# Draining of the remaining output stores at the end of the sync queue's staging loop, in a raw-semaphore conditioned FFN kernel

A Trainium2 kernel in raw Bass, reviewed for correctness before it was run.

## The reference

~~~python
import numpy as np
import jax
import jax.numpy as jnp
def _softmax(x, axis=-1):
    return jax.nn.softmax(x, axis=axis)
def _gelu(x):
    return jax.nn.gelu(x, approximate=True)
def _silu(x):
    return jax.nn.silu(x)
def _sigmoid(x):
    return jax.nn.sigmoid(x)
def _layernorm(x, axis=-1, eps=1e-05):
    m = jnp.mean(x, axis=axis, keepdims=True)
    v = jnp.var(x, axis=axis, keepdims=True)
    return (x - m) / jnp.sqrt(v + eps)
def _scatter_add(tgt, idx, src, axis=0):
    return tgt.at[idx].add(src)
def _segment_sum(src, seg, n):
    return jax.ops.segment_sum(src, seg, n)
kernel_name = 'mk_adaln_ffn_d1_seqx_r2_b56b73'
def setup_inputs(seed: int=0):
    np.random.seed(seed)
    _w = jnp.asarray
    def _rec_inputs():
        import jax
        import jax.numpy as jnp
        _rk = jax.random.key(seed)
        x = -0.0003929 + 0.9999 * jax.random.normal(jax.random.fold_in(_rk, 1), (16, 512, 512), jnp.float32)
        _lenS = 512 - jax.random.randint(jax.random.fold_in(_rk, 7), (16,), 0, max(1, 512 // 4) + 1, jnp.int32)
        _lenS2 = 512 - jax.random.randint(jax.random.fold_in(_rk, 8), (16,), 0, max(1, 512 // 4) + 1, jnp.int32)
        fside_Bx1x1024x16_0 = 0.00222621 + 0.99962 * jax.random.normal(jax.random.fold_in(_rk, 11), (16, 1, 512, 16), jnp.float32)
        cond_1024 = -0.00745576 + 0.997402 * jax.random.normal(jax.random.fold_in(_rk, 12), (16, 512), jnp.float32)
        return (x, fside_Bx1x1024x16_0, cond_1024)
    x, fside_Bx1x1024x16_0, cond_1024 = _rec_inputs()
    def _L0_cond_setup():
        import jax, jax.numpy as jnp
        import numpy as np
        B, F_, IN, OUT, R = (32, 256, 512, 512, 16)
        key = jax.random.key(seed)
        ks = jax.random.split(key, 6)
        x = jax.random.normal(ks[0], (B, F_, IN), dtype=jnp.float32)
        u = jax.random.normal(ks[1], (B, 1, OUT, R), dtype=jnp.float32)
        v = jax.random.normal(ks[2], (B, 1, IN, R), dtype=jnp.float32)
        b = jax.random.normal(ks[3], (B, 1, OUT), dtype=jnp.float32)
        lim = 1.0 / np.sqrt(IN)
        W = jax.random.uniform(ks[4], (OUT, IN), minval=-lim, maxval=lim, dtype=jnp.float32)
        fc_bias = jax.random.uniform(ks[5], (OUT,), minval=-lim, maxval=lim, dtype=jnp.float32)
        return {'x': x, 'u': u, 'v': v, 'b': b, 'W': W, 'fc_bias': fc_bias}
    _L0_cond_all = _L0_cond_setup()
    _L0_cond_in = {k: v for k, v in _L0_cond_all.items() if k in ('W', 'fc_bias')}
    del _L0_cond_all
    def _L0_ffn_setup():
        import jax, jax.numpy as jnp
        import numpy as np
        N_BLOCKS = 16
        BLOCK = 128
        TOP_K = N_BLOCKS // 4
        key = jax.random.key(seed)
        ks = jax.random.split(key, 7)
        D, H = (512, 2048)
        s = lambda k, shape, scale: jax.random.normal(k, shape, dtype=jnp.float32) * scale
        return {'x': s(ks[0], (4, 2048, D), 1.0), 'w_router': s(ks[1], (D, N_BLOCKS), 0.03), 'b_router': s(ks[2], (N_BLOCKS,), 0.01), 'w1': s(ks[3], (H, D), 0.03), 'b1': s(ks[4], (H,), 0.01), 'w2': s(ks[5], (D, H), 0.03), 'b2': s(ks[6], (D,), 0.01)}
    _L0_ffn_all = _L0_ffn_setup()
    _L0_ffn_in = {k: v for k, v in _L0_ffn_all.items() if k in ('w_router', 'b_router', 'w1', 'b1', 'w2', 'b2')}
    del _L0_ffn_all
    return {'x': x, 'fside_Bx1x1024x16_0': fside_Bx1x1024x16_0, 'cond_1024': cond_1024, 'L0_cond_W': _L0_cond_in['W'], 'L0_cond_fc_bias': _L0_cond_in['fc_bias'], 'L0_ffn_w_router': _L0_ffn_in['w_router'], 'L0_ffn_b_router': _L0_ffn_in['b_router'], 'L0_ffn_w1': _L0_ffn_in['w1'], 'L0_ffn_b1': _L0_ffn_in['b1'], 'L0_ffn_w2': _L0_ffn_in['w2'], 'L0_ffn_b2': _L0_ffn_in['b2']}
def reference(x, fside_Bx1x1024x16_0, cond_1024, L0_cond_W, L0_cond_fc_bias, L0_ffn_w_router, L0_ffn_b_router, L0_ffn_w1, L0_ffn_b1, L0_ffn_w2, L0_ffn_b2):
    import jax
    import jax.numpy as jnp
    def _L0_cond_ref(x, u, v, b, W, fc_bias):
        import jax, jax.numpy as jnp
        import numpy as np
        B, F_, IN, OUT, R = (32, 256, 512, 512, 16)
        inch = x.shape[-1]
        r = v.shape[-1]
        z1 = jnp.einsum('bfi,bir->bfr', x, v[:, 0]) / inch
        z = jnp.einsum('bfr,bor->bfo', z1, u[:, 0]) / r
        y = jnp.einsum('bfi,oi->bfo', x, W) + fc_bias + z + b
        return jax.nn.gelu(y, approximate=False)
    def _L0_ffn_ref(x, w_router, b_router, w1, b1, w2, b2):
        import jax, jax.numpy as jnp
        import numpy as np
        N_BLOCKS = 16
        BLOCK = 128
        TOP_K = N_BLOCKS // 4
        orig_shape = x.shape
        D = orig_shape[-1]
        xf = x.reshape(-1, D)
        prob = jax.nn.softmax(xf @ w_router + b_router, axis=-1)
        _, idx = jax.lax.top_k(prob, TOP_K)
        mask = (idx[:, :, None] == jnp.arange(N_BLOCKS)[None, None, :]).any(axis=1)
        mask = mask.astype(x.dtype)
        w1b = w1.reshape(N_BLOCKS, BLOCK, D)
        b1b = b1.reshape(N_BLOCKS, BLOCK)
        w2b = jnp.transpose(w2.reshape(D, N_BLOCKS, BLOCK), (1, 2, 0))
        h = jax.nn.relu(jnp.einsum('nd,ebd->neb', xf, w1b) + b1b[None])
        y = jnp.einsum('neb,ebd,ne->nd', h, w2b, mask)
        y = y + b2[None, :]
        return y.reshape(orig_shape)
    x = x + _L0_ffn_ref(_L0_cond_ref(x, fside_Bx1x1024x16_0, fside_Bx1x1024x16_0, cond_1024[:, None, :], L0_cond_W, L0_cond_fc_bias), L0_ffn_w_router, L0_ffn_b_router, L0_ffn_w1, L0_ffn_b1, L0_ffn_w2, L0_ffn_b2)
    return x
_drawn_inputs = setup_inputs
def setup_inputs(seed=0):
    import zlib
    import numpy as np
    out = dict(_drawn_inputs(seed))
    spreads = {}
    factors = {'L0_ffn_b1': 8.0, 'L0_ffn_b2': 5.677}
    for name, (base, spread) in spreads.items():
        noise = np.random.default_rng([zlib.crc32(name.encode()), seed]).standard_normal(out[name].shape)
        drawn = base * np.exp(spread * noise) if base else spread * noise
        out[name] = jnp.asarray(drawn.astype(out[name].dtype))
    for name, factor in factors.items():
        out[name] = (out[name] * factor).astype(out[name].dtype)
    return out
~~~

## The kernel before

This version deadlocked:

~~~text
DeadlockException: Deadlock detected!
simulate(): machine quiescent with 5 timeline(s) still parked — deadlock:
  core 0 I-14120: parked on SemWait { wait: SyncWait { sync_type: semaphore, id: 97, ant_name: Some("barrier_Pool_Activation_PE_DVE_SP_release"), wait_mode: sem_ge_imm, wait_value: Some(1), wait_reg: None }, receive_overhead_ns: 4 }
  core 0 I-14122: parked on SemWait { wait: SyncWait { sync_type: semaphore, id: 97, ant_name: Some("barrier_Pool_Activation_PE_DVE_SP_release"), wait_mode: sem_ge_imm, wait_value: Some(1), wait_reg: None }, receive_overhead_ns: 12 }
  core 0 I-14124: parked on SemWait { wait: SyncWait { sync_type: semaphore, id: 97, ant_name: Some("barrier_Pool_Activation_PE_DVE_SP_release"), wait_mode: sem_ge_imm, wait_value: Some(1), wait_reg: None }, receive_overhead_ns: 11 }
  core 0 I-14128: parked on SemWait { wait: SyncWait { sync_type: semaphore, id: 96, ant_name: Some("barrier_Pool_Activation_PE_DVE_SP_gather"), wait_mode: sem_ge_imm, wait_value: Some(4), wait_reg: None }, receive_overhead_ns: 8 }
  core 0 I-659: parked on SemWait { wait: SyncWait { sync_type: semaphore, id: 111, ant_name: Some("s_st1"), wait_mode: sem_ge_imm, wait_value: Some(192), wait_reg: None }, receive_overhead_ns: 0 }
  Core 0: SP is stuck at I-659 (EventSemaphore, just after kernel.py:232): s_st1 (Sem111) is 176 and must be >= 192. Everything found on this core that adds to it has run; SP I-607 (DMACopy, kernel.py:232) is the last in program order.
[cut]
~~~

~~~python
from contextlib import ExitStack
import concourse.bass as bass
from concourse import mybir
P = 128
NT = 16
D = 512
NE = 16
KC = D // P
NTOK = 512
TOPK = 4
NSTAGE = 5
NBANK = 4
NHB = 3
ALU = mybir.AluOpType
ACT = mybir.ActivationFunctionType
AX = mybir.AxisListType
F32 = mybir.dt.float32
F32R = mybir.dt.float32r
BF16 = mybir.dt.bfloat16
LOWRANK_SCALE = 1.0 / (512 * 16)
KEEP = 3.3895313892515355e38
HI, LO = 0, 1
def tensor_order():
    out = [("we", 0, k) for k in range(KC)] + [("W", 0, c) for c in range(KC)]
    out += [("r", 0), ("lt", 0), ("f1", 0, 0), ("mt", 0), ("f1", 0, 1)]
    for t in range(NT):
        more = t + 1 < NT
        for e in range(12):
            out.append(("f1", t, e + 2))
            if more and 4 <= e + 2 <= 7:
                out.append(("we", t + 1, e - 2))
            out.append(("f2", t, e))
        if more:
            out += [("f1", t, 14), ("f1", t, 15)]
            out += [("W", t + 1, c) for c in range(KC)]
            out += [("f2", t, 12), ("r", t + 1), ("f2", t, 13), ("lt", t + 1), ("f2", t, 14),
                    ("f1", t + 1, 0), ("mt", t + 1), ("f2", t, 15), ("f1", t + 1, 1)]
        else:
            out += [("f1", t, 14), ("f2", t, 12), ("f1", t, 15), ("f2", t, 13), ("f2", t, 14), ("f2", t, 15)]
    return out
def side_order(order):
    out = [("F", 0)]
    for k in range(KC):
        out += [("xh", 0, k), ("we", 0, k)]
    out += [("wl", 0, k) for k in range(KC)] + [("xl", 0, k) for k in range(KC)] + [("const", 0), ("ws", 0)]
    for g in order:
        kind, t = g[0], g[1]
        if kind == "we":
            if t > 0:
                out += [g, ("wl", t, g[2])]
            continue
        if kind == "f2":
            if g[2] == 15:
                out.append(("y", t))
            continue
        if kind == "f1":
            e = g[2]
            if e == 0:
                continue
            if t == 0 and e + 1 < NE:
                out.append(("ws", e + 1))
            out.append(g)
            if t + 1 < NT:
                if e == 3:
                    out.append(("F", t + 1))
                if 8 <= e <= 11:
                    out += [("xh", t + 1, e - 8), ("xl", t + 1, e - 8)]
            if e != 15 or t + 1 == NT:
                out.append(("relu", t, e))
            continue
        out.append(g)
        if kind == "W" and g[2] == KC - 1 and t > 0:
            out.append(("relu", t - 1, 15))
        if kind == "r" and t == 0:
            out.append(("ws", 1))
        if kind == "mt":
            out += [("f1", t, 0), ("relu", t, 0)]
    return out
def stage_order(side):
    out = []
    for g in side:
        if g[0] == "F":
            out.append(g)
        elif g[0] == "we":
            out.append(g)
        elif g[0] == "xh" and g[1] > 0:
            out.append(g)
        elif g[0] == "ws":
            out += [("ws", g[1], 0), ("ws", g[1], 1)]
        elif g[0] == "y":
            out += [("y", g[1], c) for c in range(KC)]
    return out
def adaln_ffn(nc, xT, fT, condT, wT, fcT, wrT, br, w1T, b1T, w2T, b2T, outT):
    order = tensor_order()
    side = side_order(order)
    stage = stage_order(side)
    slot_of = {g: n for n, g in enumerate(stage)}
    banked = [g for g in order if g[0] != "f2"]
    bank_of = {g: n for n, g in enumerate(banked)}
    with ExitStack() as ctx:
        def sb(name, shape, dt):
            return ctx.enter_context(nc.sbuf_tensor(name, shape, dt))
        def sem(name):
            return ctx.enter_context(nc.semaphore(name))
        w1s = sb("w1s", [P, NE, 2, D], F32R)
        w2s = sb("w2s", [P, NE, 2, D], F32R)
        wls = sb("wls", [P, KC, 2, D], F32R)
        xs = sb("xs", [P, KC, 2, NTOK], F32R)
        gs = sb("gs", [P, KC, 2, NTOK], F32R)
        hs = sb("hs", [P, NHB, 2, NTOK], F32R)
        fa = sb("fa", [P, D], F32R)
        fb = sb("fb", [P, D], F32R)
        wrs = sb("wrs", [P, KC, 2 * NE], F32R)
        stg = sb("stg", [P, NSTAGE, D], F32)
        tv = sb("tv", [P, 2, NTOK], F32)
        tg = sb("tg", [P, 2, NTOK], F32)
        lgT = sb("lgT", [2 * NE, NTOK], F32)
        mrow = sb("mrow", [NE, NTOK], BF16)
        mflat = sb("mflat", [P, 4, NTOK], BF16)
        mbc = sb("mbc", [P, 2, NTOK], BF16)
        idb = sb("idb", [P, P], BF16)
        idf = sb("idf", [2 * NE, 2 * NE], F32)
        lgs = sb("lgs", [P, 4, NE], F32)
        fcb = sb("fcb", [P, KC], F32)
        cnd = sb("cnd", [P, NT, KC], F32)
        gbias = sb("gbias", [P, NT, KC], F32)
        b1c = sb("b1c", [P, NE], F32)
        b2c = sb("b2c", [P, KC], F32)
        brc = sb("brc", [2 * NE, 1], F32)
        wrf = sb("wrf", [P, KC, NE], F32)
        lmax = sb("lmax", [P, 4], F32)
        lsub = sb("lsub", [P, 4, NE], F32)
        lexp = sb("lexp", [P, 4, NE], F32)
        lsum = sb("lsum", [P, 4], F32)
        lrec = sb("lrec", [P, 4], F32)
        prob = sb("prob", [P, 4, NE + 4], F32)
        top = sb("top", [P, 4, 8], F32)
        rep = sb("rep", [P, 4, NE + 4], F32)
        keep = sb("keep", [P, 4, NE], BF16)
        yb = [ctx.enter_context(nc.psum_tensor(f"yb{c}", [P, NTOK], F32)) for c in range(KC)]
        wb = [ctx.enter_context(nc.psum_tensor(f"wb{c}", [P, NTOK], F32)) for c in range(NBANK)]
        msk = sb("msk", [P, 2], F32)
        s_x0 = [sem(f"s_x0{k}") for k in range(KC)]
        s_msk = sem("s_msk")
        s_ld = [sem(f"s_ld{n}") for n in range(NSTAGE)]
        s_st = [sem(f"s_st{n}") for n in range(NSTAGE)]
        s_cld = sem("s_cld")
        s_z = sem("s_z")
        s_bz = sem("s_bz")
        s_cst = sem("s_cst")
        s_gb = sem("s_gb")
        s_wrh = sem("s_wrh")
        s_wrl = sem("s_wrl")
        p_we, p_W, p_r, p_lt, p_mt = (sem(n) for n in ("p_we", "p_W", "p_r", "p_lt", "p_mt"))
        p_f1, p_f2, p_y = (sem(n) for n in ("p_f1", "p_f2", "p_y"))
        a_fh, a_wh, a_xh, a_sh = (sem(n) for n in ("a_fh", "a_wh", "a_xh", "a_sh"))
        a_gel, a_relu, a_exp, a_mrow = (sem(n) for n in ("a_gel", "a_relu", "a_exp", "a_mrow"))
        v_fl, v_wa, v_wl, v_xl, v_sl = (sem(n) for n in ("v_fl", "v_wa", "v_wl", "v_xl", "v_sl"))
        v_gh, v_gl, v_t, v_l, v_lg = (sem(n) for n in ("v_gh", "v_gl", "v_t", "v_l", "v_lg"))
        v_mx, v_sub, v_k, v_keep, v_y = (sem(n) for n in ("v_mx", "v_sub", "v_k", "v_keep", "v_y"))
        v_lgs = sem("v_lgs")
        g_bc = sem("g_bc")
        d_mask = sem("d_mask")
        def f2_done(t, e):
            if e == 15:
                return p_y, 4 * (t + 1)
            return p_f2, 15 * t + e + 1
        def bank_read(g):
            kind, t = g[0], g[1]
            if kind == "we":
                return v_wa, 4 * t + g[2] + 1
            if kind == "W":
                return a_gel, 4 * t + g[2] + 1
            if kind == "r":
                return v_lg, t + 1
            if kind == "lt":
                return v_lgs, t + 1
            if kind == "mt":
                return a_mrow, t + 1
            return v_t, 16 * t + g[2] + 1
        def stage_read(n):
            g = stage[n]
            kind, t = g[0], g[1]
            if kind == "F":
                return v_fl, 2 * (t + 1)
            if kind == "we":
                return v_wl, 4 * t + g[2] + 1
            if kind == "xh":
                return v_xl, 4 * t + g[2] + 1
            if kind == "ws":
                return v_sl, 2 * t + g[2] + 1
            return s_st[n % NSTAGE], 16 * len([m for m in range(n % NSTAGE, n + 1, NSTAGE) if stage[m][0] == "y"])
        def bank(g):
            return wb[bank_of[g] % NBANK]
        def piece(g):
            if g[:2] == ("xh", 0):
                return (tv, tg)[g[2] // 2][:, g[2] % 2, :]
            return stg[:, slot_of[g] % NSTAGE, :]
        def piece_in(g):
            if g[:2] == ("xh", 0):
                return s_x0[g[2]], 16
            n = slot_of[g]
            return s_ld[n % NSTAGE], 16 * (n // NSTAGE + 1)
        def waiter(eng):
            seen = {}
            def wait(pair):
                s, v = pair
                if v > 0 and seen.get(s.name, 0) < v:
                    seen[s.name] = v
                    eng.wait_ge(s, v)
            return wait
        block = ctx.enter_context(nc.Block())
        @block.sync
        def _(sp):
            wait = waiter(sp)
            def source(g):
                kind = g[0]
                if kind == "F":
                    return fT[g[1]]
                if kind == "we":
                    return wT[g[2]]
                if kind == "ws":
                    return (w1T, w2T)[g[2]][g[1]]
                return xT[g[1], g[2]]
            def load(n):
                if n >= NSTAGE:
                    wait(stage_read(n - NSTAGE))
                sp.dma_start(stg[:, n % NSTAGE, :], source(stage[n])).then_inc(s_ld[n % NSTAGE], 16)
            def store(n):
                _, t, c = stage[n]
                wait((v_y, 4 * t + c + 1))
                sp.dma_start(outT[t, c], stg[:, n % NSTAGE, :]).then_inc(s_st[n % NSTAGE], 16)
            for n in range(len(stage)):
                if n == KC + 1:
                    for dst, src in ((wrf[:, :, :], wrT), (fcb[:, :], fcT), (cnd[:, :, :], condT),
                                     (b1c[:, :], b1T), (b2c[:, :], b2T)):
                        sp.dma_start(dst, src).then_inc(s_cld, 16)
                    wait((s_bz, 1))
                    sp.dma_start(brc[0:NE, :], br).then_inc(s_cld, 16)
                if n >= NSTAGE and stage[n - NSTAGE][0] == "y":
                    store(n - NSTAGE)
                load(n)
                if 1 <= n <= KC:
                    sp.dma_start(piece(("xh", 0, n - 1)), xT[0, n - 1]).then_inc(s_x0[n - 1], 16)
            for n in range(len(stage) - KC, len(stage)):
                store(n)
            for n in range(NSTAGE):
                mine = len([m for m in range(n, len(stage), NSTAGE) if stage[m][0] == "y"])
                sp.wait_ge(s_st[n], 16 * mine)
        @block.gpsimd
        def _(pool):
            wait = waiter(pool)
            pool.memset(idb[:, :], 0.0).then_inc(s_z, 1)
            pool.memset(idf[:, :], 0.0).then_inc(s_z, 1)
            wait((s_z, 2))
            for m in (idb, idf):
                pool.affine_select(out=m[:, :], in_=m[:, :], compare_op=ALU.not_equal, fill=1.0, base=0,
                                   pattern=[[-1, m.shape[1]]], channel_multiplier=1).then_inc(s_cst, 1)
            for i in range(NT * NE):
                t, e = divmod(i, NE)
                wait((d_mask, 16 * (t + 1)))
                if i >= 2:
                    wait((v_t, i - 1))
                q = 32 * (e // 4)
                pool.partition_broadcast(mbc[:, i % 2, :], mflat[q:q + 1, e % 4, :]).then_inc(g_bc, 1)
        @block.scalar
        def _(act):
            wait = waiter(act)
            for g in side:
                kind, t = g[0], g[1]
                if kind == "const":
                    wait((s_cld, 96))
                    act.activation(wrs[:, :, 0:NE], wrf[:, :, :], ACT.Copy).then_inc(s_wrh, 1)
                elif kind == "F":
                    wait(piece_in(g))
                    wait((p_we, 4 * t))
                    act.activation(fb[:, :], piece(g), ACT.Copy).then_inc(a_fh, 1)
                elif kind == "we":
                    wait((v_wa, 4 * t + g[2] + 1))
                    wait((p_W, 4 * t))
                    act.activation(wls[:, g[2], HI, :], piece(g), ACT.Copy).then_inc(a_wh, 1)
                elif kind == "xh":
                    wait(piece_in(g))
                    wait((p_W, 4 * t))
                    act.activation(xs[:, g[2], HI, :], piece(g), ACT.Copy).then_inc(a_xh, 1)
                elif kind == "ws":
                    for j, w in enumerate((w1s, w2s)):
                        wait(piece_in(("ws", t, j)))
                        act.activation(w[:, t, HI, :], piece(("ws", t, j)), ACT.Copy).then_inc(a_sh, 1)
                elif kind == "W":
                    n = 4 * t + g[2]
                    wait((s_gb, 1))
                    wait((v_gl, n - 1))
                    wait((p_W, n + 1))
                    act.activation(tg[:, n % 2, :], bank(g)[:, :], ACT.Gelu,
                                   bias=gbias[:, t, g[2]:g[2] + 1]).then_inc(a_gel, 1)
                elif kind == "lt":
                    wait((v_sub, t + 1))
                    act.activation(lexp[:, :, :], lsub[:, :, :], ACT.Exp).then_inc(a_exp, 1)
                elif kind == "mt":
                    wait((p_mt, t + 1))
                    wait((d_mask, 16 * t))
                    act.activation(mrow[:, :], bank(g)[0:NE, :].bitcast(BF16)[:, 0:NTOK], ACT.Copy).then_inc(a_mrow, 1)
                    wait((g_bc, NE * t))
                    wait((a_mrow, t + 1))
                    act.dma_start(mflat[0:97:32, :, :], mrow[:, :]).then_inc(d_mask, 16)
                elif kind == "relu":
                    i = NE * t + g[2]
                    wait((v_t, i + 1))
                    if i >= NHB:
                        wait(f2_done(*divmod(i - NHB, NE)))
                    act.activation(hs[:, i % NHB, HI, :], tv[:, i % 2, :], ACT.Relu).then_inc(a_relu, 1)
        @block.vector
        def _(dve):
            wait = waiter(dve)
            chain = [0]
            def step(ins):
                chain[0] += 1
                ins.then_inc(v_k, 1)
                wait((v_k, chain[0]))
            dve.memset(brc[:, :], 0.0).then_inc(s_bz, 1)
            for q in range(4):
                dve.memset(msk[32 * q:32 * q + 32, 0:1], -1.0 if q % 2 else 0.0).then_inc(s_msk, 1)
                dve.memset(msk[32 * q:32 * q + 32, 1:2], -1.0 if q >= 2 else 0.0).then_inc(s_msk, 1)
            step(dve.memset(prob[:, :, :], -1.0))
            for g in side:
                kind, t = g[0], g[1]
                if kind == "const":
                    wait((s_cld, 96))
                    dve.tensor_tensor(gbias[:, :, :], cnd[:, :, :],
                                      fcb[:, :].unsqueeze(1).broadcast_to([P, NT, KC]), ALU.add).then_inc(s_gb, 1)
                    wait((s_wrh, 1))
                    dve.tensor_tensor(wrs[:, :, NE:2 * NE], wrf[:, :, :], wrs[:, :, 0:NE].bitcast(F32),
                                      ALU.subtract).then_inc(s_wrl, 1)
                elif kind == "F":
                    wait((s_msk, 8))
                    wait((a_fh, t + 1))
                    for j, dst in enumerate((fa, fb)):
                        dve.scalar_tensor_tensor(dst[:, :], fb[:, :].bitcast(F32), msk[:, j:j + 1], piece(g),
                                                 ALU.mult, ALU.add).then_inc(v_fl, 1)
                elif kind == "we":
                    n = 4 * t + g[2]
                    wait((p_we, n + 1))
                    wait(piece_in(g))
                    dve.scalar_tensor_tensor(piece(g), bank(g)[:, :], LOWRANK_SCALE, piece(g),
                                             ALU.mult, ALU.add).then_inc(v_wa, 1)
                elif kind == "wl":
                    wait((a_wh, 4 * t + g[2] + 1))
                    dve.tensor_tensor(wls[:, g[2], LO, :], piece(("we", t, g[2])), wls[:, g[2], HI, :].bitcast(F32),
                                      ALU.subtract).then_inc(v_wl, 1)
                elif kind == "xl":
                    wait((a_xh, 4 * t + g[2] + 1))
                    dve.tensor_tensor(xs[:, g[2], LO, :], piece(("xh", t, g[2])), xs[:, g[2], HI, :].bitcast(F32),
                                      ALU.subtract).then_inc(v_xl, 1)
                elif kind == "ws":
                    for j, w in enumerate((w1s, w2s)):
                        wait((a_sh, 2 * t + j + 1))
                        dve.tensor_tensor(w[:, t, LO, :], piece(("ws", t, j)), w[:, t, HI, :].bitcast(F32),
                                          ALU.subtract).then_inc(v_sl, 1)
                elif kind == "W":
                    n = 4 * t + g[2]
                    wait((a_gel, n + 1))
                    wait((p_f1, NE * t))
                    dve.tensor_copy(gs[:, g[2], HI, :], tg[:, n % 2, :]).then_inc(v_gh, 1)
                    wait((v_gh, n + 1))
                    dve.tensor_tensor(gs[:, g[2], LO, :], tg[:, n % 2, :], gs[:, g[2], HI, :].bitcast(F32),
                                      ALU.subtract).then_inc(v_gl, 1)
                elif kind == "r":
                    wait((p_r, t + 1))
                    dve.tensor_scalar(lgT[:, :], bank(g)[0:2 * NE, :], brc[:, 0:1], None, ALU.add).then_inc(v_lg, 1)
                elif kind == "lt":
                    halves = bank(g)[:, 0:8 * NE].rearrange("p (q h e) -> p q e h", q=4, h=2)
                    lg = lgs[:, :, :]
                    wait((p_lt, t + 1))
                    dve.tensor_reduce(lg, halves, AX.X, ALU.add).then_inc(v_lgs, 1)
                    wait((v_lgs, t + 1))
                    dve.tensor_reduce(lmax[:, :], lg, AX.X, ALU.max).then_inc(v_mx, 1)
                    wait((v_mx, t + 1))
                    dve.tensor_tensor(lsub[:, :, :], lg, lmax[:, :].unsqueeze(2).broadcast_to([P, 4, NE]),
                                      ALU.subtract).then_inc(v_sub, 1)
                    wait((a_exp, t + 1))
                    step(dve.tensor_reduce(lsum[:, :], lexp[:, :, :], AX.X, ALU.add))
                    step(dve.reciprocal(lrec[:, :], lsum[:, :]))
                    step(dve.tensor_tensor(prob[:, :, 0:NE], lexp[:, :, :],
                                           lrec[:, :].unsqueeze(2).broadcast_to([P, 4, NE]), ALU.mult))
                    for q in range(4):
                        last = dve.max(top[:, q, :], prob[:, q, 0:NE])
                        if q < 3:
                            chain[0] += 1
                            last.then_inc(v_k, 1)
                    step(last)
                    step(dve.memset(top[:, :, TOPK:8], -1.0))
                    for q in range(4):
                        last = dve.match_replace(rep[:, q, :], top[:, q, :], prob[:, q, :], -2.0)
                        if q < 3:
                            chain[0] += 1
                            last.then_inc(v_k, 1)
                    step(last)
                    dve.tensor_scalar(keep[:, :, :], rep[:, :, 0:NE], -1.5, KEEP,
                                      ALU.is_lt, ALU.mult).then_inc(v_keep, 1)
                elif kind == "f1":
                    i = NE * t + g[2]
                    wait((p_f1, i + 1))
                    wait((g_bc, i + 1))
                    wait((v_l, i - 1))
                    dve.scalar_tensor_tensor(tv[:, i % 2, :], bank(g)[:, :], b1c[:, g[2]:g[2] + 1],
                                             mbc[:, i % 2, :], ALU.add, ALU.min).then_inc(v_t, 1)
                elif kind == "relu":
                    i = NE * t + g[2]
                    wait((a_relu, i + 1))
                    dve.scalar_tensor_tensor(hs[:, i % NHB, LO, :], tv[:, i % 2, :], 0.0,
                                             hs[:, i % NHB, HI, :].bitcast(F32), ALU.max,
                                             ALU.subtract).then_inc(v_l, 1)
                elif kind == "y":
                    for c in range(KC):
                        src = piece(("y", t, c))
                        wait(piece_in(("y", t, c)))
                        wait((p_y, 4 * t + c + 1))
                        dve.scalar_tensor_tensor(src, yb[c][:, :], b2c[:, c:c + 1], src,
                                                 ALU.add, ALU.add).then_inc(v_y, 1)
        def first_layer1(pe, wait):
            outs = [bank(("W", 0, c)) for c in range(KC)]
            for a, b, w_in, x_in in ((HI, HI, a_wh, a_xh), (LO, HI, v_wl, a_xh)):
                for k in range(KC):
                    wait((w_in, k + 1))
                    wait((x_in, k + 1))
                    for c in range(KC):
                        if a == HI and k == 0:
                            wait(bank_read(banked[bank_of[("W", 0, c)] - NBANK]))
                        pe.matmul(outs[c][:, :], wls[:, k, a, c * P:(c + 1) * P], xs[:, k, b, :],
                                  start=(a == HI and k == 0), stop=False)
            wait((v_xl, KC))
            for c in range(KC):
                for k in range(KC):
                    last = pe.matmul(outs[c][:, :], wls[:, k, HI, c * P:(c + 1) * P], xs[:, k, LO, :],
                                     start=False, stop=(k == KC - 1))
                last.then_inc(p_W, 1)
        @block.tensor
        def _(pe):
            wait = waiter(pe)
            def split3(out, pairs):
                n = 3 * len(pairs)
                terms = [(w(HI), x(HI)) for w, x in pairs] + [(w(LO), x(HI)) for w, x in pairs]
                terms += [(w(HI), x(LO)) for w, x in pairs]
                for j, (w, x) in enumerate(terms):
                    last = pe.matmul(out, w, x, start=(j == 0), stop=(j == n - 1))
                return last
            for g in order:
                kind, t = g[0], g[1]
                if kind == "W" and t == 0:
                    if g[2] == 0:
                        first_layer1(pe, wait)
                    continue
                if kind != "f2":
                    n = bank_of[g]
                    if n >= NBANK:
                        wait(bank_read(banked[n - NBANK]))
                    out = bank(g)
                if kind == "we":
                    k = g[2]
                    wait((v_fl, 2 * (t + 1)))
                    pe.matmul(out[:, :], fa[:, k * P:(k + 1) * P], fb[:, :], start=True, stop=True).then_inc(p_we, 1)
                elif kind == "W":
                    c = g[2]
                    wait((v_wl, 4 * (t + 1)))
                    wait((v_xl, 4 * (t + 1)))
                    split3(out[:, :], [
                        (lambda h, k=k: wls[:, k, h, c * P:(c + 1) * P], lambda h, k=k: xs[:, k, h, :])
                        for k in range(KC)]).then_inc(p_W, 1)
                elif kind == "r":
                    wait((s_wrl, 1))
                    for j in range(2 * KC):
                        h, k = divmod(j, KC)
                        wait((v_gh if h == HI else v_gl, 4 * t + k + 1))
                        last = pe.matmul(out[0:2 * NE, :], wrs[:, k, :], gs[:, k, h, :],
                                         start=(j == 0), stop=(j == 2 * KC - 1))
                    last.then_inc(p_r, 1)
                elif kind == "lt":
                    wait((s_cst, 2))
                    wait((v_lg, t + 1))
                    for q in range(4):
                        last = pe.transpose(out[:, 2 * q * NE:2 * (q + 1) * NE], lgT[:, q * P:(q + 1) * P],
                                            idf[:, :])
                    last.then_inc(p_lt, 1)
                elif kind == "mt":
                    wait((v_keep, t + 1))
                    for q in range(4):
                        last = pe.transpose(out[0:NE, :].bitcast(BF16)[:, q * P:(q + 1) * P], keep[:, q, :],
                                            idb[:, :])
                    last.then_inc(p_mt, 1)
                elif kind == "f1":
                    e = g[2]
                    wait((v_gl, 4 * (t + 1)))
                    wait((v_sl, 2 * (e + 1)))
                    split3(out[:, :], [
                        (lambda h, k=k: w1s[:, e, h, k * P:(k + 1) * P], lambda h, k=k: gs[:, k, h, :])
                        for k in range(KC)]).then_inc(p_f1, 1)
                else:
                    e = g[2]
                    i = NE * t + e
                    hb = hs[:, i % NHB, :, :]
                    wait((a_relu, i + 1))
                    for c in range(KC):
                        if e == 0:
                            wait((v_y, 4 * (t - 1) + c + 1))
                        wait((v_l, i + 1))
                        for j, (a, b) in enumerate(((HI, HI), (LO, HI), (HI, LO))):
                            last = pe.matmul(yb[c][:, :], w2s[:, e, a, c * P:(c + 1) * P], hb[:, b, :],
                                             start=(e == 0 and j == 0), stop=(e == NE - 1 and j == 2))
                        if e == NE - 1:
                            last.then_inc(p_y, 1)
                    if e < NE - 1:
                        last.then_inc(p_f2, 1)
def kernel(**inputs):
    import numpy as _np
    import concourse.bacc as _bacc
    from concourse import mybir as _mybir
    from concourse.bass_utils import run_bass_kernel_spmd as _run
    a = {k: _np.asarray(v) for k, v in inputs.items()}
    def lay(v):
        return _np.ascontiguousarray(v)
    f = _np.zeros((16, 4, 32, 512), a["fside_Bx1x1024x16_0"].dtype)
    f[:, :, 0:16, :] = a["fside_Bx1x1024x16_0"][:, 0].transpose(0, 2, 1)[:, None]
    arrays = {
        "xT": lay(a["x"].transpose(0, 2, 1).reshape(16, 4, 128, 512)),
        "fT": f.reshape(16, 128, 512),
        "condT": lay(a["cond_1024"].reshape(16, 4, 128).transpose(2, 0, 1)),
        "wT": lay(a["L0_cond_W"].transpose(1, 0).reshape(4, 128, 512)),
        "fcT": lay(a["L0_cond_fc_bias"].reshape(4, 128).transpose(1, 0)),
        "wrT": lay(a["L0_ffn_w_router"].reshape(4, 128, 16).transpose(1, 0, 2)),
        "br": lay(a["L0_ffn_b_router"].reshape(16, 1)),
        "w1T": lay(a["L0_ffn_w1"].reshape(16, 128, 4, 128).transpose(0, 3, 2, 1).reshape(16, 128, 512)),
        "b1T": lay(a["L0_ffn_b1"].reshape(16, 128).transpose(1, 0)),
        "w2T": lay(a["L0_ffn_w2"].transpose(1, 0).reshape(16, 128, 512)),
        "b2T": lay(a["L0_ffn_b2"].reshape(4, 128).transpose(1, 0)),
    }
    nc = _bacc.Bacc("TRN2", target_bir_lowering=False, num_devices=1, dynamic_dma_scratch_size=1024)
    args = [nc.dram_tensor(n, v.shape, _mybir.dt.from_np(v.dtype), kind="ExternalInput").ap()
            for n, v in arrays.items()]
    args.append(nc.dram_tensor("outT", (16, 4, 128, 512), _mybir.dt.float32, kind="ExternalOutput").ap())
    adaln_ffn(nc, *args)
    r = _run(nc, [arrays], core_ids=[0])
    return _np.ascontiguousarray(r.results[0]["outT"].reshape(16, 512, 512).transpose(0, 2, 1))
~~~

## The change

The sync engine streams its staged loads and every output store through a ring of `NSTAGE` staging slots. An output is stored just before its slot is reloaded, so the last outputs have no later load to trigger them. The tail loop after the main loop issues those stores over the last `NSTAGE` ring entries. The engine then waits until each slot's store semaphore has reached its full count.

~~~diff
--- before.py
+++ after.py
@@ -241,9 +241,9 @@
                     store(n - NSTAGE)
                 load(n)
                 if 1 <= n <= KC:
                     sp.dma_start(piece(("xh", 0, n - 1)), xT[0, n - 1]).then_inc(s_x0[n - 1], 16)
-            for n in range(len(stage) - KC, len(stage)):
+            for n in range(len(stage) - NSTAGE, len(stage)):
                 store(n)
             for n in range(NSTAGE):
                 mine = len([m for m in range(n, len(stage), NSTAGE) if stage[m][0] == "y"])
                 sp.wait_ge(s_st[n], 16 * mine)
~~~

## The check

The check is the build for the chip, then a run in the instruction-level simulator with its race detector on. The run must end, and the outputs must be finite and agree with the reference within bounds. The ways it can end:

A. it passes
B. a data race: two accesses to the same memory (SBUF, PSUM or DRAM) that nothing orders, a PSUM bank conflict among them
C. a semaphore race: a wait that different increments can meet, or an increment or clear that is not ordered with a wait and can change what the wait sees
D. deadlock or hang: instructions wait on each other for ever, whether the build finds the cycle, the simulator stops, or the run times out
E. NaN or inf turns up in an output or on the way
F. wrong values: finite, but they differ from the reference by more than the check allows
G. a read of memory that was never written or still holds another tile's data, or an access out of bounds
H. the build refuses the kernel: no space, an operand or instruction that the hardware rules do not allow, or a check of the builder such as low-precision accumulation
I. the chip stops the program with an error

## The review, before the run

**Tail stores.** The main loop stores `n - NSTAGE` for `n` up to `len(stage) - 1`, so the last entry it can store is `len(stage) - 6`. `stage` holds 16 F, 64 we, 60 xh, 32 ws and 64 y entries, 236 in all. The loop ends at entry 230, and the tail must cover 231 to 235. The old range began at 232. Entry 231 uses slot 231 % 5 = 1, which matches the report of `s_st1` at 176 instead of 192.

**Is entry 231 a y?** `store` unpacks `_, t, c = stage[n]`, so an F entry would break the build, and a three-part we or xh entry would store the wrong data. After `("f2", 14, 15)` the order has only t = 15 work. F and xh need `t + 1 < NT`, we needs `more`, and ws needs `t == 0`. The list therefore ends y(14,0..3), y(15,0..3), and entry 231 is ("y", 14, 3). No entry is stored twice, because 231 is above the main loop's limit.

**Waits in the tail.** `wait((v_y, 4 * t + c + 1))` asks for 60, then 61 to 64. DVE makes 4 × 16 = 64 increments. The five stores use slots 1, 2, 3, 4, 0, one each. `mine` counts every y in a slot, and now every one has a store. The other engines were parked only at the end barrier, so no second deadlock is visible.

**Staging ring.** `load(n)` waits for `stage_read(n - NSTAGE)`, so each `s_ld` and `s_st` has one DMA in flight. we and xh slots are released by `v_wl` and `v_xl`. DVE raises those after waiting for ACT's `a_wh` or `a_xh`, so both readers are covered. `s_cld` mixes six DMAs, but every wait is for 96, the full sum.

**PSUM.** `yb` and `wb` take all 8 banks. PE waits for `bank_read` of the occupant four back before writing. `yb[c]` restarts only after `v_y` of the previous batch. `first_layer1` interleaves four groups in four separate banks, so no start flag clears another group's bits; the Trainium skill's page "PSUM — Partial Sum Buffer" states that this clearing covers one bank over the written quadrants.

**Other SBUF reuse.**
- `tv`: f1 waits `v_l` ≥ i-1. Safe.
- `tg`: gelu waits `v_gl` ≥ n-1. Its start-up x pieces are covered because `p_W` follows `v_xl` ≥ 4. Safe.
- `hs`: relu i waits for `f2_done` of i-3. Safe.
- `gs`: waits `p_f1` ≥ 16t, and PE order puts the router matmul before that. Safe.
- `wls`, `xs`: ACT waits `p_W` ≥ 4t, and the LO write follows through `a_wh` or `a_xh`. Safe.
- `mbc`, `mflat`, `mrow`: guarded by `v_t`, `g_bc` and `d_mask`. Safe.
- `keep`, `lgT`: `p_lt` of this batch follows the previous `mt` in PE order, and the previous `p_lt` covers `lgT`. Safe.
- Same-engine DVE read-after-write in the softmax chain goes through `step` or a named semaphore. Safe.

**Layouts.** wT is [in, out], w1T is [e, p, (k b)], and w2T is [e, b, d]; all agree with their slices. `mflat[0:97:32]` places block e at partition 32·(e//4), column e%4, as Pool reads it. The output is transposed back on the host.

**Numerics.** The four 32-row groups of `fa` and `fb` give hi·hi, lo·hi, hi·lo and lo·lo. The large products use three split terms. `KEEP` is the largest finite bf16, so `min` passes kept blocks; others become at most 0 and relu clears them. The four -1 pads in `prob` absorb the four -1 entries of `top`, so exactly four blocks per token are marked. Everything these steps read is written first: `prob` pads by the memset, `brc` rows 16–31 by the memset, and the `lt` and `mt` bank columns by the transposes.

**Least trust.** No values have been compared yet, because the earlier run stopped before its results. The top-4 choice is the sensitive spot: a near tie between the 4th and 5th logit could flip a token's block. Errors near fp32 level make that rare.

Chances: A 0.89, B 0.02, C 0.01, D 0.02, E 0.01, F 0.04, G 0.005, H 0.004, I 0.001.

Forecast: A

## The result

The version passed the check.

## Why

**The tail now covers the ring.** The main loop stores `n - NSTAGE`, and its last trip is n = 235, because `stage` holds 16 F, 64 we, 60 xh, 32 ws and 64 y entries, 236 in all. The last entry it can store is therefore 230. The new tail, `range(len(stage) - NSTAGE, len(stage))`, stores 231 to 235. The old tail began at `len(stage) - KC` = 232.

Entry 231 is ("y", 14, 3). The last four entries are y(15, 0..3), and nothing is staged between them and y(14), since after the opening entries F, we and xh are emitted only for a following batch, and ws only during t = 0.

**The earlier run decides this.** It ended with SP at `s_st1 (Sem111) is 176 and must be >= 192`, one store short. Entry 231 is in slot 231 % 5 = 1. The other four parked timelines waited only on the barrier semaphores, so the other engines had finished their own work. With the range as the only change, the run passed.

**Final waits.** `mine` counts every y entry in a slot, and `store` adds 16 for each, so `sp.wait_ge(s_st[n], 16 * mine)` is exact. A range one entry longer, starting at `len(stage) - NSTAGE - 1`, would store entry 230 a second time; not run.

**Slot reuse.** For a y slot, `store(n - NSTAGE)` precedes `load(n)`, whose `wait(stage_read(n - NSTAGE))` asks for the full store count. The store waits for `wait((v_y, 4 * t + c + 1))`, so DVE's in-place sum is finished. Swapping `store` and `load` would make SP wait for a store it had not issued; not run. Each slot has its own semaphore and one DMA in flight. The Trainium skill's page "DMA: Bandwidth & Descriptors" says that only the full 16 means all data landed, and that two in-flight DMAs on one semaphore can satisfy a wait early.

**PSUM.** PE passes `wait(bank_read(banked[n - NBANK]))` before reusing a `wb` bank. `first_layer1` makes the same wait for each of its four banks at `a == HI and k == 0`. Its four interleaved groups lie in four banks, so each start flag clears only its own group. Each output fills a whole bank, so placing two of them in one bank would let the second group's start overwrite the first group's partial sum, and the later matmuls of both would add into the same words; not run.

**Two-deep and three-deep buffers.** In f1, `wait((v_l, i - 1))` means block i − 2 has left `tv`, and DVE raised that only after `a_relu`, so ACT has read it too. `wait(f2_done(*divmod(i - NHB, NE)))` frees `hs` after block i − 3. Pool's `wait((v_t, i - 1))` frees `mbc`. A value one lower in Pool's wait would let the broadcast overwrite a block that DVE may still be reading; not run. For `tv`, DVE's own order already puts relu i − 1, with its `a_relu` wait, before f1 of block i.

**Numbers.** The split terms HI·HI, LO·HI and HI·LO are there to keep most of the fp32 precision through the F32R products. `ALU.min` against 0 followed by `ACT.Relu` removes unselected blocks.

**Not settled.** The pass shows agreement within bounds, not the margin. No run shows how close the nearest fourth and fifth logits lie.

## On a chip

The Trainium skill's page "ScalarE: Activation LUTs" says activation functions are table fits with error budgets, so Gelu on a chip, feeding the router and the top-4 choice, may differ slightly from the reference's. How closely the simulator follows those tables, or the chip's F32R products, is not shown.

## The review in hindsight

The review was right. The step that decided it was counting `stage` to 236, placing the main loop's last store at 230, and matching entry 231 to slot 1 of the reported semaphore. It then checked that 231 really is a y entry, which matters because `store` takes any three-part entry it is given.

It also used the barrier lines in the earlier report to see that the other engines had finished, and so gave a second deadlock a low chance. Its stated weak spot, a near tie in the top-4 choice, did not show within the bounds. The pass does not say how far from a tie the inputs are.

There is no real flaw in the argument.

## What to carry to other kernels

When a loop handles entry n − k while loading entry n, the tail must handle exactly the last k entries, where k is that lag (here the ring depth) and not some other constant of similar size. Count the whole list, find the last index the main loop handles, and check that the tail starts at the next one and that every entry there is of the kind it expects. If a final wait is one DMA short, compute the list index modulo the ring size and look for the entry that lands in the named slot. In a deadlock report, check whether the other engines are parked only at the end barrier, which shows how far the rest got.
